# A change to a kernel

A Trainium2 kernel in raw Bass. Each change is traced through the code before it is run; then its result is given, and at the end why.

## The inputs

From the reference program:

~~~python
kernel_name = 'mk_prb_d2_jaxref_r4_91a37f'
~~~

The reference program's inputs, by name, type and shape:

~~~text
L0_attn_x: float32 [1, 4096, 256]
L0_attn_Wq: float32 [1024, 256]
L0_attn_Wk: float32 [1024, 256]
L0_attn_Wv: float32 [1024, 256]
L0_attn_Wo: float32 [256, 1024]
L0_attn_Wg: float32 [16, 256]
L0_attn_Wb: float32 [16, 256]
L0_attn_cq_w: float32 [1024, 1, 4]
L0_attn_cq_b: float32 [1024]
L0_attn_ck_w: float32 [1024, 1, 4]
L0_attn_ck_b: float32 [1024]
L0_attn_cv_w: float32 [1024, 1, 4]
L0_attn_cv_b: float32 [1024]
L0_ffn_router_w: float32 [16, 256]
L0_ffn_router_bias: float32 [16]
L0_ffn_up_proj: float32 [16, 256, 128]
L0_ffn_gate_proj: float32 [16, 256, 128]
L0_ffn_down_proj: float32 [16, 128, 256]
L0_ffn_sh_gate: float32 [256, 256]
L0_ffn_sh_up: float32 [256, 256]
L0_ffn_sh_down: float32 [256, 256]
L1_attn_Wq: float32 [256, 256]
L1_attn_bq: float32 [256]
L1_attn_Wk: float32 [256, 256]
L1_attn_bk: float32 [256]
L1_attn_Wv: float32 [256, 256]
L1_attn_bv: float32 [256]
L1_attn_Wo: float32 [256, 256]
L1_attn_bo: float32 [256]
L1_ffn_router_prob: float32 [4, 512, 4]
L1_ffn_norm_w: float32 [256]
L1_ffn_norm_b: float32 [256]
L1_ffn_q_w: float32 [256, 256]
L1_ffn_q_b: float32 [256]
L1_ffn_k_w: float32 [256, 256]
L1_ffn_k_b: float32 [256]
L1_ffn_v_w: float32 [256, 256]
L1_ffn_v_b: float32 [256]
L1_ffn_o_w: float32 [256, 256]
L1_ffn_o_b: float32 [256]
~~~

## The kernel

This version passes the check below. Parts that the changes do not touch are left out, as marked.

~~~python
from contextlib import ExitStack
import numpy as np
import concourse.bass as bass
from concourse import mybir
F32 = mybir.dt.float32
F16 = mybir.dt.float16
U32 = mybir.dt.uint32
ALU = mybir.AluOpType
ACT = mybir.ActivationFunctionType
AX = mybir.AxisListType
P = 128
T = 4096
D = 256
KC = D // P
NT = T // P
BLK = 512
NB = T // BLK
H0, KD = 16, 64
NPAIR = H0 * KD // P
C = 64
NCH = T // C
CPB = BLK // C
LEVELS = 6
TAPS = 4
NE, HID = 16, 128
# ... lines 26 to 37 left out
def shape_constants():
    p = np.arange(P)
    half, s = p // C, p % C
    t = np.arange(C)
# ... lines 42 to 74 left out
    at = 0
    for name, a in parts.items():
        CONST_COLS[name] = (at, at + a.shape[1])
        at += a.shape[1]
# ... lines 79 to 85 left out
def looped(nc, eng, count):
    return nc.Fori(0, count, engines=[eng.engine], hint_back_edge=True)
# ... lines 88 to 90 left out
    for (sem, _), value in zip(waits, values):
        eng.wait_ge(sem, value)
def phase_norm_router(nc, g, ctx):
    def sb(name, shape, dt=F32):
        return ctx.enter_context(nc.sbuf_tensor(name, shape, dt))
    def ps(name, shape):
        return ctx.enter_context(nc.psum_tensor(name, shape, F32))
    sems = []
    def sem(name):
        sems.append(ctx.enter_context(nc.semaphore(name)))
        return sems[-1]
    G = BLK // P
    x_all = sb("x_all", [P, NT, D])
    stats = sb("stats", [P, G, 6])
    mean_var = sb("mean_var", [P, G, 2])
    var_eps = sb("var_eps", [P, G])
# ... lines 107 to 115 stand in the diff
    top_f = sb("top_f", [P, G, 2])
    gap = sb("gap", [P, G])
    gap_e = sb("gap_e", [P, G])
    total = sb("total", [P, G])
    share = sb("share", [P, G])
    chosen = [sb(f"chosen{k}", [P, NT, NE]) for k in range(TOPK)]
    both = sb("both", [P, NT, NE])
    tile_sum = sb("tile_sum", [NT, NE])
    sum_before = sb("sum_before", [NT, NT, NE])
    n_tok = sb("n_tok", [NE, 1])
    above = sb("above", [NE, NT])
    n_tile = sb("n_tile", [NE, 1])
    n_tile_b = sb("n_tile_b", [NE, P])
# ... lines 129 to 132 left out
    late = sb("late_const", [P, CONSTANTS.shape[1] - EARLY_COLS])
    def late_c(name):
        return late[:, CONST_COLS[name][0] - EARLY_COLS:CONST_COLS[name][1] - EARLY_COLS]
    z_gates = sb("z_gates", [P, NCH, 2 * NPAIR])
    log_decay = sb("log_decay", [P, NCH, NPAIR])
    CPT = P // NPAIR
    sums_t = sb("sums_t", [P, NCH // CPT, P])
    z_abs = sb("z_abs", [P, NCH, NPAIR])
    z_exp = sb("z_exp", [P, NCH, NPAIR])
    z_ln = sb("z_ln", [P, NCH, NPAIR])
    b_exp = sb("b_exp", [P, NCH, NPAIR])
    p_xt = [ps(f"p_xt{n}", [P, 512]) for n in range(G)]
    p_logits = ps("p_logits", [P, 512])
# ... lines 146 to 152 stand in the diff
    logit_d, top_d, at_d, gap_d, gap_e_d = (sem(s) for s in ("logit_d", "top_d", "at_d", "gap_d", "gap_e_d"))
    wt_d, chosen_d, both_d = (sem(s) for s in ("wt_d", "chosen_d", "both_d"))
    tile_sum_d, tile_sum_s, sum_before_d, n_tok_d, n_tok_s, above_d, n_tile_d, n_tile_b_d = (
        sem(s) for s in ("tile_sum_d", "tile_sum_s", "sum_before_d", "n_tok_d", "n_tok_s", "above_d", "n_tile_d", "n_tile_b_d"))
    last_tile_d, last_tile_s, done_by_d, owner_d, owner_s, slot_mm, picked_d, slot_d, slot_s = (
        sem(s) for s in ("last_tile_d", "last_tile_s", "done_by_d", "owner_d", "owner_s", "slot_mm", "picked_d", "slot_d", "slot_s"))
    tail_v, tail_a = sem("tail_v"), sem("tail_a")
    cum_d, rows_d, sums_out = sem("cum_d"), sem("rows_d"), sem("sums_out")
    g.used_sems = sems
# ... lines 162 to 173 stand in the diff
        for dst, src in g.proj_loads:
            sp.dma_start(dst, src).then_inc(g.proj_in, 16)
        for dst, src in g.expert_loads:
            sp.dma_start(dst, src).then_inc(g.experts_in, 16)
        sp.wait_ge(tail_v, 6)
        for q in range(NCH // CPT):
            for h in range(2):
                sp.dma_start(g.sums_d[q * CPT:(q + 1) * CPT, h, :].rearrange("c (n t) -> c n t", t=C),
                             sums_t[:, q, h * C:(h + 1) * C]).then_inc(sums_out, 16)
        sp.wait_ge(rows_out, 16 * NB)
        sp.wait_ge(sums_out, 16 * 2 * (NCH // CPT))
# ... lines 185 to 192 stand in the diff
                v.bn_stats(stats[:, r, :], x_all[:, bass.ds(i * G + r, 1), :].rearrange("p a d -> p (a d)")).then_inc(stats_d, 1)
            for r in range(G):
                wait_apart(dve, g, (stats_d, i * G + (r + 1)))
                v.bn_aggr(mean_var[:, r, :], stats[:, r, :]).then_inc(mean_d, 1)
        def normalise(i):
            dve.wait_ge(rstd_d, i + 1)
            dve.wait_ge(xt_d, i * G)
            dve.wait_ge(rows_out, i * 16)
            for r in range(G):
                v.tensor_scalar(xn[:, r, :], x_all[:, bass.ds(i * G + r, 1), :].rearrange("p a d -> p (a d)"),
# ... lines 203 to 209 stand in the diff
            for r in range(G):
                v.max(top[:, r, :], logits[:, r, :]).then_inc(top_d, 1)
            dve.wait_ge(top_d, i * G + G)
            v.tensor_tensor(gap[:], top[:, :, 1], top[:, :, 0], ALU.subtract).then_inc(gap_d, 1)
            for r in range(G):
                v.max_index(top_at[:, r, :], top[:, r, :], logits[:, r, :]).then_inc(at_d, 1)
            dve.wait_ge(at_d, i * G + G)
            v.tensor_copy(top_f[:], top_at[:, :, 0:2]).then_inc(wt_d, 1)
            dve.wait_ge(gap_e_d, i + 1)
            v.tensor_scalar(total[:], gap_e[:], 1.0, None, ALU.add).then_inc(wt_d, 1)
            dve.wait_ge(wt_d, i * 5 + 2)
            v.reciprocal(share[:], total[:]).then_inc(wt_d, 1)
            dve.wait_ge(wt_d, i * 5 + 3)
            v.tensor_scalar(g.weight[:, bass.ds(i * G, G), 0], share[:], 0.5, None, ALU.mult).then_inc(wt_d, 1)
            dve.wait_ge(wt_d, i * 5 + 4)
            v.tensor_tensor(g.weight[:, bass.ds(i * G, G), 1], g.weight[:, bass.ds(i * G, G), 0], gap_e[:], ALU.mult).then_inc(wt_d, 1)
            for r in range(G):
                for k in range(TOPK):
                    v.tensor_scalar(chosen[k][:, bass.ds(i * G + r, 1), :].rearrange("p a e -> p (a e)"), g.c("iota"), top_f[:, r, k:k + 1], None,
# ... lines 229 to 239 stand in the diff
        v.tensor_tensor(both[:], chosen[0][:], chosen[1][:], ALU.add).then_inc(both_d, 1)
        zg, zb = z_gates[:, :, 0:NPAIR], z_gates[:, :, NPAIR:]
        dve.wait_ge(z_d, NB)
        v.scalar_tensor_tensor(z_abs[:], zg, -1.0, zg, ALU.mult, ALU.max).then_inc(tail_v, 1)
        dve.wait_ge(tail_a, 2)
        v.scalar_tensor_tensor(log_decay[:], zg, 0.0, z_ln[:], ALU.min, ALU.subtract).then_inc(tail_v, 1)
        dve.wait_ge(tail_a, 3)
        v.tensor_scalar(b_exp[:], b_exp[:], 1.0, None, ALU.add).then_inc(tail_v, 1)
        dve.wait_ge(tail_v, 3)
        v.reciprocal(g.beta[:], b_exp[:]).then_inc(tail_v, 1)
        def slots():
            dve.wait_ge(late_in, 32)
            dve.wait_ge(tile_sum_d, 1)
            v.tensor_copy(tile_sum[:], p_logits[0:NT, 0:NE]).then_inc(tile_sum_s, 1)
# ... lines 254 to 257 left out
            v.tensor_copy(n_tok[:], p_gates[0:NE, 0:1]).then_inc(n_tok_s, 1)
# ... lines 259 to 265 left out
            v.tensor_copy(last_tile[:], p_gates[0:NE, 4:5]).then_inc(last_tile_s, 1)
# ... lines 267 to 277 left out
            v.tensor_scalar(g.owner[:], p_gates[:, 8:8 + SLOT_TILES], NE - 1.0, None, ALU.min).then_inc(owner_s, 1)
# ... lines 279 to 284 left out
    def _(pool):
        po = nc.gpsimd
        po.memset(g.minus_half[:], -0.5).then_inc(eps_d, 1)
        with looped(nc, pool, NB) as i:
            wait_apart(pool, g, (xn_d, i * G), (mean_d, i * G + G))
            po.tensor_scalar(var_eps[:], mean_var[:, :, 1], EPS, None, ALU.add).then_inc(eps_d, 1)
            pool.wait_ge(eps_d, i + 2)
            po.tensor_tensor(rstd[:], var_eps[:], spread(g.minus_half[:], [P, G]), ALU.pow).then_inc(rstd_d, 1)
            wait_apart(pool, g, (stage_d, i * G + G))
            po.tensor_copy(g.xn_t[:, :, bass.ds(i * BLK, BLK)].rearrange("p c (r t) -> p c r t", r=G),
                           xn_t[:].rearrange("p r c t -> p c r t")).then_inc(kept_d, 1)
    @block.scalar
    def _(act):
        a = nc.scalar
        def stage(i):
            act.wait_ge(lin_d, i)
            act.wait_ge(kept_d, i)
            act.wait_ge(xn_d, i * G + G)
            for r in range(G):
                act.wait_ge(xt_d, i * G + (r + 1))
# ... lines 305 to 312 stand in the diff
        stage(0)
        with looped(nc, act, NB - 1) as i:
            exponential(i)
            stage(i + 1)
        exponential(NB - 1)
        act.wait_ge(tail_v, 1)
        a.activation(z_exp[:], z_abs[:], ACT.Exp, scale=-1.0).then_inc(tail_a, 1)
        act.wait_ge(tail_a, 1)
        a.activation(z_ln[:], z_exp[:], ACT.Ln, bias=1.0).then_inc(tail_a, 1)
        a.activation(b_exp[:], z_gates[:, :, NPAIR:], ACT.Exp, scale=-1.0).then_inc(tail_a, 1)
    @block.tensor
    def _(pe):
        te = nc.tensor
        pe.wait_ge(w_in, 48)
        pe.wait_ge(g.const_in, 16)
        def products(i):
            pe.wait_ge(stage_d, i * G)
            for r in range(G):
                pe.wait_ge(xn_d, i * G + (r + 1))
                for c in range(KC):
                    last = te.transpose(p_xt[r][:, c * P:(c + 1) * P], xn[:, r, c * P:(c + 1) * P], g.c("eye"))
                last.then_inc(xt_d, 1)
            pe.wait_ge(logit_d, i)
            pe.wait_ge(z_d, i)
# ... lines 337 to 360 stand in the diff
            te.matmul(p_slot[:], ones[0:NT, :], sum_before[:].rearrange("p r e -> p (r e)"), start=False, stop=False)
            pe.wait_ge(n_tile_d, 1)
            te.matmul(p_gates[0:NE, 4:5], late_c("experts_up_to")[0:NE, :], n_tile[:], start=True, stop=True).then_inc(last_tile_d, 1)
            pe.wait_ge(n_tile_b_d, 1)
            te.matmul(p_slot[:], n_tile_b[:], late_c("slots_before")[0:NE, :], start=False, stop=True).then_inc(slot_mm, 1)
            pe.wait_ge(done_by_d, 1)
            te.matmul(p_gates[:, 8:8 + SLOT_TILES], ones[0:NE, :], done_by[:], start=True, stop=True).then_inc(owner_d, 1)
        products(0)
        with looped(nc, pe, NB - 1) as i:
            products(i + 1)
        slots()
        pe.wait_ge(tail_v, 2)
        te.matmul(p_cum[:], g.c("running"), log_decay[:].rearrange("p c n -> p (c n)"), start=True, stop=True).then_inc(cum_d, 1)
# ... lines 374 to 377 left out
def phase_projections(nc, g, ctx):
    def sb(name, shape, dt=F32):
        return ctx.enter_context(nc.sbuf_tensor(name, shape, dt))
    sems = []
    def sem(name):
        sems.append(ctx.enter_context(nc.semaphore(name)))
        return sems[-1]
# ... lines 385 to 387 left out
    RING = 4
# ... lines 389 to 393 left out
    CPH = HB // (2 * C)
# ... lines 395 to 419 left out
    def _(sp):
        sp.dma_start(conv_w[:], g.given["conv_w"][:, :, :, :]).then_inc(conv_in, 16)
        sp.dma_start(conv_b[:], g.given["conv_b"][:, :, :]).then_inc(conv_in, 16)
        def store(n, p, h):
            sp.dma_start(g.couples_d["kqv"[n]][h * CPH:(h + 1) * CPH, :, p, :].rearrange("c k t -> k c t"),
                         conv_of(n, p)[:, h * HB:(h + 1) * HB].rearrange("k (c t) -> k c t", t=2 * C)).then_inc(stored[n], 16)
# ... lines 426 to 441 left out
    def _(pe):
        te = nc.tensor
# ... lines 444 to 451 left out
        for j, n, p in groups():
            for b in range(NB):
                u = j * NB + b
                if u >= RING:
                    pe.wait_ge(raw_d, u + 1 - RING)
                for c in range(KC):
                    last = te.matmul(p_proj[u % RING][:], g.proj_w_sb[:, n, c, p * P:(p + 1) * P], g.xn_t[:, c, b * BLK:(b + 1) * BLK],
# ... lines 459 to 463 left out
    def _(act):
# ... lines 465 to 483 left out
        for j, n, p in groups():
            for b in range(NB):
                u = j * NB + b
# ... lines 487 to 495 left out
                a.activation(raw[:, j % 2, HALO + b * BLK:HALO + (b + 1) * BLK], p_proj[u % RING][:], ACT.Copy).then_inc(raw_d, 1)
# ... lines 497 to 505 left out
    def _(dve):
# ... lines 507 to 512 left out
        def taps(j, n, p, h):
            dve.wait_ge(raw_d, j * NB + (h + 1) * (NB // HALVES))
# ... lines 515 to 538 left out
def phase_delta(nc, g, ctx):
    def sb(name, shape, dt=F32):
        return ctx.enter_context(nc.sbuf_tensor(name, shape, dt))
    def ps(name):
        return ctx.enter_context(nc.psum_tensor(name, [P, NPAIR, C], F32))
    sems = []
    def sem(name):
        sems.append(ctx.enter_context(nc.semaphore("d_" + name)))
        return sems[-1]
    def sem2(name):
        return [sem(f"{name}{x}") for x in range(2)]
    W = [P, NPAIR, C]
# ... lines 551 to 554 left out
    k_t, q_t, v_t = (sb(n, [P, 2, NPAIR, 2, C]) for n in ("k_t", "q_t", "v_t"))
    sums = sb("sums", [P, 2, NPAIR, C])
    wo = sb("wo", [P, NPAIR, D])
    diff = [sb(f"diff{x}", W) for x in range(2)]
    grow = sb("grow", [P, 4, NPAIR, C + 1])
    rel = sb("rel", [P, 4, NPAIR, C + 1])
    upper = [sb(f"upper{x}", W) for x in range(2)]
    k_g = sb("k_g", [P, 4, NPAIR, C])
    qk = sb("qk", [P, 4, NPAIR, C])
# ... lines 564 to 568 left out
    inv_fin = sb("inv_fin", [P, 4, NPAIR, C])
    k_row = sb("k_row", [P, 4, NPAIR, C])
# ... lines 571 to 575 left out
    o_t = sb("o_t", [P, 2, NPAIR, C])
# ... lines 577 to 595 left out
    def heads():
        for p in range(NPAIR):
            for h in range(2):
                yield p, slice(h * C, (h + 1) * C)
    def per_pair(t, c):
        return spread(t[:, bass.ds(c, 1), :].rearrange("p a n -> p (a n)").unsqueeze(2), W)
# ... lines 602 to 621 left out
    def couples(engine, one):
        for it in (-1, 0):
            one(fixed(engine, it), fixed(engine, it + 1), fixed(engine, it + 2))
        with looped(nc, engine, TRIPS) as i:
# ... lines 626 to 633 left out
    def _(sp):
        sp.dma_start(wo[:], g.given["wo_t"].rearrange("(n p) d -> p n d", p=P)).then_inc(wo_in, 16)
        def load(name, dst, n):
            src = g.couples_d[name][bass.ds(n.c, 1)].rearrange("a p n t -> p (a n) t")
            return sp.dma_start(dst[:, n.odd].rearrange("p n x t -> p n (x t)"), src)
        def load_keys(n):
            for x in range(2):
                for h in range(2):
                    sp.dma_start(sums[h * C:(h + 1) * C, x].rearrange("p n t -> p (n t)"),
                                 spread(g.sums_d[bass.ds(n.chunk[x], 1), h, :], [C, NPAIR * C])).then_inc(k_in[n.odd], 16)
            load("k", k_t, n).then_inc(k_in[n.odd], 16)
        def load_rows(n):
            if not n.first:
                sp.wait_ge(scattered[n.odd], n.emptied)
            sp.dma_start(rows[:, n.odd, :], g.xn_d[bass.ds(n.c * P, P), :]).then_inc(rows_in[n.odd], 16)
# ... lines 649 to 652 left out
        def one(post, pre, ahead):
            if ahead is None:
                return
            if post is not None:
                for x in range(2):
                    sp.wait_ge(row_d[x], post.now)
                    sp.wait_ge(kg_d[x], post.now)
                    sp.wait_ge(grow_d[x], post.now)
            if pre is not None:
                for x in range(2):
                    sp.wait_ge(diff_d[x], pre.now)
                    sp.wait_ge(grow_d[x], pre.now)
            load_keys(ahead)
            if post is not None:
                sp.wait_ge(res_d, post.ended[1])
            load("v", v_t, ahead).then_inc(v_in[ahead.odd], 16)
            if post is not None:
                sp.wait_ge(o_d, post.ended[1])
            load("q", q_t, ahead).then_inc(q_in[ahead.odd], 16)
            load_rows(ahead)
# ... lines 673 to 676 left out
    def _(pe):
        te = nc.tensor
# ... lines 679 to 738 left out
        def project(n, pairs):
# ... lines 740 to 742 left out
            for p in pairs:
                for x in range(2):
                    last = te.matmul(out[x * C:(x + 1) * C, 0:D], o_t[:, x, p, :], wo[:, p, :], start=p == 0, stop=p == NPAIR - 1)
# ... lines 746 to 794 left out
    def _(act):
# ... lines 796 to 813 left out
        def keep_residual(n, x):
            act.wait_ge(res_d, n.ended[x])
            a.activation(resid[:], p_a[:], ACT.Copy).then_inc(ress_d, 1)
        def keep_rows(n, x):
# ... lines 818 to 820 left out
            a.activation(k_row[:, n.ring[x]], p_pre[x][:], ACT.Copy).then_inc(rows_d[x], 1)
        def keep_outputs(n, x):
            act.wait_ge(proj_d, n.last)
            act.wait_ge(o_d, n.ended[x])
            a.activation(o_t[:, x], p_a[:], ACT.Copy).then_inc(ocp_d, 1)
        def one(post, pre, ahead):
            if post is not None:
                keep_residual(post, 0)
            if pre is not None:
                keep_rows(pre, 0)
                keep_rows(pre, 1)
            if post is not None:
                keep_outputs(post, 0)
            if post is not None:
                keep_residual(post, 1)
                keep_outputs(post, 1)
            if ahead is not None:
                for x in range(2):
                    grown(ahead, x)
                    related(ahead, x)
            if post is not None:
                act.wait_ge(proj_d, post.now)
                a.activation(g.attn_tok[:, bass.ds(post.c, 1), :].rearrange("p a d -> p (a d)"),
                             p_b[:].rearrange("p n t -> p (n t)")[:, 0:D], ACT.Copy).then_inc(tok_d, 1)
# ... lines 845 to 849 left out
    def _(dve):
# ... lines 851 to 855 left out
        def decays(n, x):
# ... lines 857 to 865 left out
            v.scalar_tensor_tensor(k_g[:, r], k_t[:, r // 2, :, r % 2, :], -1.0, grow[:, r, :, 0:C], ALU.mult, ALU.mult).then_inc(kg_d[x], 1)
# ... lines 867 to 901 left out
        def one(post, pre, ahead):
            if pre is not None:
                take_upper(pre, 0)
                take_upper(pre, 1)
                attention(pre, 0)
            if post is not None:
                take_updates(post, 0)
            if pre is not None:
                attention(pre, 1)
            if post is not None:
                take_state(post, 0)
            if pre is not None:
                mask_step(pre, 0, 1)
                mask_step(pre, 1, 1)
            for k in range(1, NL):
                if pre is not None:
                    for x in range(2):
                        add_low(pre, x, k)
                        add_up(pre, x, k)
                    if k == NL - 1 and ahead is not None:
                        decays(ahead, 0)
                    mask_step(pre, 0, k + 1)
                if post is not None and k in (1, 3):
                    (take_updates if k == 1 else take_state)(post, 1)
                if pre is not None:
                    mask_step(pre, 1, k + 1)
            if ahead is not None:
                decays(ahead, 1)
            if pre is not None:
                for x in range(2):
                    add_up(pre, x, NL)
# ... lines 933 to 936 left out
    def _(pool):
# ... lines 938 to 942 left out
        def decay_state(n, x):
            pool.wait_ge(state_d, n.ended[x])
            po.tensor_tensor(state_dec[:], state[:], spread(grow[:, n.ring[x], :, C:C + 1], W), ALU.mult).then_inc(sdec_d, 1)
        def scale_rel(n, x):
            pool.wait_ge(half_d[x], n.level[0])
            pool.wait_ge(rel_d[x], n.now)
            po.tensor_tensor(upper[x][:], rel[:, n.ring[x], :, 0:C], per_pair(g.beta, n.chunk[x]), ALU.mult).then_inc(relb_d[x], 1)
# ... lines 950 to 960 left out
        def decay_updates(n, x):
            pool.wait_ge(u_d, n.ended[x])
            po.tensor_tensor(u_dec[:], u[:], spread(rel[:, n.ring[x], :, C:C + 1], W), ALU.mult).then_inc(udec_d, 1)
# ... lines 964 to 968 left out
        def scatter(n):
            if not n.first:
                pool.wait_ge(scattered[n.odd], n.emptied)
            po.tensor_copy(place[:, n.odd, :], g.slot[:, bass.ds(n.c, 1), :].rearrange("p a k -> p (a k)")).then_inc(place_d, 1)
            wait_apart(pool, g, (place_d, n.now), (rows_in[n.odd], n.filled))
            for k in range(TOPK):
                po.indirect_dma_start(g.slots_d[:, :], bass.IndirectOffsetOnAxis(ap=place[:, n.odd, k:k + 1], axis=0),
                                      rows[:, n.odd, :], None).then_inc(scattered[n.odd], 16)
        def one(post, pre, ahead):
            if post is not None:
                decay_state(post, 0)
            if pre is not None:
                first_low(pre, 0)
                first_low(pre, 1)
            if post is not None:
                decay_updates(post, 0)
            if pre is not None:
                first_inverse(pre, 0)
                first_inverse(pre, 1)
            if pre is not None:
                grow_queries(pre, 0)
                grow_queries(pre, 1)
            if post is not None:
                decay_state(post, 1)
                decay_updates(post, 1)
                scatter(post)
            if ahead is not None:
                for x in range(2):
                    scale_rel(ahead, x)
# ... lines 998 to 1000 left out
def phase_experts(nc, g, ctx):
    def sb(name, shape, dt=F32):
        return ctx.enter_context(nc.sbuf_tensor(name, shape, dt))
    sems = []
    def sem(name):
        sems.append(ctx.enter_context(nc.semaphore("e_" + name)))
        return sems[-1]
    RING = 8
# ... lines 1009 to 1024 left out
    x_in = [sem(f"x_in{n}") for n in range(RING)]
# ... lines 1026 to 1028 left out
        sem(n) for n in ("xt", "xtc", "gu", "tanh", "silu", "glu", "ht", "htc", "dn", "y"))
# ... lines 1030 to 1035 left out
    def _(sp):
        def load(j):
            if j >= RING:
                sp.wait_ge(xt_d, j - RING + 1)
            sp.dma_start(x_tile[:, j % RING, :], g.slots_d[j * P:(j + 1) * P, :]).then_inc(x_in[j % RING], 16)
        for j in range(LEAD):
            load(j)
        pieces = [(down[:], g.given["down_w"].rearrange("e p d -> p e d"))]
        for c in range(KC):
            for half, w in ((slice(0, HID), "gate_p"), (slice(HID, 2 * HID), "up_w")):
                pieces.append((gate_up[:, c, :, half], g.given[w][:, c * P:(c + 1) * P, :].rearrange("e p h -> p e h")))
# ... lines 1047 to 1058 left out
    def _(pe):
        te = nc.tensor
        pe.wait_ge(g.experts_in, 16 * len(g.expert_loads))
        def shared_in(b):
            for u in range(2):
# ... lines 1064 to 1066 left out
                for p_n, w in ((p_gate, g.sh_gate_sb), (p_up, g.sh_up_sb)):
                    for c in range(KC):
                        last = te.matmul(p_n[u][:], w[:, c, u * P:(u + 1) * P], g.xn_t[:, c, b * BLK:(b + 1) * BLK], start=c == 0, stop=c == KC - 1)
# ... lines 1070 to 1081 left out
        for b in range(NB):
            if b + 1 < NB:
# ... lines 1084 to 1086 left out
        def one(x, gu, h, dn):
            if x is not None:
                if x >= 2:
                    pe.wait_ge(xtc_d, x - 1)
                pe.wait_ge(x_in[x % RING], (x // RING + 1) * 16)
                for c in range(KC):
                    last = te.transpose(p_x[x % 2][:, c * P:(c + 1) * P], x_tile[:, x % RING, c * P:(c + 1) * P], g.c("eye"))
                last.then_inc(xt_d, 1)
            if gu is not None:
                e = pe.value_load(g.owner[0:1, gu:gu + 1], min_val=0, max_val=NE - 1)
                pe.wait_ge(sglu_d, 2 * NB)
                if gu >= 2:
                    pe.wait_ge(glu_d, gu - 1)
                pe.wait_ge(xtc_d, gu + 1)
                for c in range(KC):
                    last = te.matmul(p_gu[gu % 2][:, 0:2 * HID], x_t[:, gu % 2, c, :], gate_up[:, c, bass.ds(e, 1), :].rearrange("p a n -> p (a n)"),
                                     start=c == 0, stop=c == KC - 1)
                last.then_inc(gu_d, 1)
            if h is not None:
                if h >= 2:
                    pe.wait_ge(htc_d, h - 1)
                pe.wait_ge(glu_d, h + 1)
                te.transpose(p_h[h % 2][:, 0:P], hidden[:, h % 2, :], g.c("eye")).then_inc(ht_d, 1)
            if dn is not None:
                e = pe.value_load(g.owner[0:1, dn:dn + 1], min_val=0, max_val=NE - 1)
                pe.wait_ge(sadd_d, 2 * NB)
                if dn >= 2:
                    pe.wait_ge(y_d, dn - 1)
                pe.wait_ge(htc_d, dn + 1)
                te.matmul(p_y[dn % 2][:, 0:D], hid_t[:, dn % 2, :], down[:, bass.ds(e, 1), :].rearrange("p a n -> p (a n)"),
                          start=True, stop=True).then_inc(dn_d, 1)
        staged(one)
    @block.scalar
    def _(act):
        a = nc.scalar
        for b in range(NB):
# ... lines 1123 to 1128 left out
        def one(x, gu, h, dn):
            if x is not None:
                if x >= 2:
                    act.wait_ge(gu_d, x - 1)
                act.wait_ge(xt_d, x + 1)
                a.activation(x_t[:, x % 2], p_x[x % 2][:, 0:D].rearrange("p (c t) -> p c t", c=KC), ACT.Copy).then_inc(xtc_d, 1)
            if gu is not None:
                if gu >= 2:
                    act.wait_ge(glu_d, gu - 1)
                act.wait_ge(gu_d, gu + 1)
                a.activation(act_h[:, gu % 2, :], p_gu[gu % 2][:, 0:HID], ACT.Tanh, scale=0.5).then_inc(tanh_d, 1)
            if dn is not None:
                if dn >= RING:
                    act.wait_ge(y_out[dn % RING], dn // RING * 16)
                act.wait_ge(dn_d, dn + 1)
                a.activation(y[:, dn % RING, :], p_y[dn % 2][:, 0:D], ACT.Copy).then_inc(y_d, 1)
        staged(one)
    @block.vector
    def _(dve):
# ... lines 1148 to 1163 left out
        for b in range(NB):
            if b + 1 < NB:
# ... lines 1166 to 1168 left out
        def one(x, gu, h, dn):
            if gu is not None:
                act_n = act_h[:, gu % 2, :]
                dve.wait_ge(tanh_d, gu + 1)
                v.scalar_tensor_tensor(act_n, act_n, 1.0, p_gu[gu % 2][:, 0:HID], ALU.add, ALU.mult).then_inc(silu_d, 1)
                if gu >= 2:
                    dve.wait_ge(ht_d, gu - 1)
                dve.wait_ge(silu_d, gu + 1)
                v.tensor_tensor(hidden[:, gu % 2, :], act_n, p_gu[gu % 2][:, HID:2 * HID], ALU.mult).then_inc(glu_d, 1)
            if h is not None:
                if h >= 2:
                    dve.wait_ge(dn_d, h - 1)
                dve.wait_ge(ht_d, h + 1)
                v.tensor_copy(hid_t[:, h % 2, :], p_h[h % 2][:, 0:P]).then_inc(htc_d, 1)
        staged(one)
def phase_second_norm(nc, g, ctx):
    def sb(name, shape, dt=F32):
        return ctx.enter_context(nc.sbuf_tensor(name, shape, dt))
    def ps(name):
        return ctx.enter_context(nc.psum_tensor(name, [P, 512], F32))
    sems = []
    def sem(name):
        sems.append(ctx.enter_context(nc.semaphore("s_" + name)))
        return sems[-1]
    NQK = 2 * KC
    x_in = sb("x_tile", [P, 2, D])
# ... lines 1195 to 1228 left out
    w_in, ready, pad_out = sem("w_in"), sem("ready"), sem("pad_out")
    cleared = sem("cleared")
    x_d = [sem(f"x_in{r}") for r in range(2)]
    routed_in = [sem(f"routed_in{r}") for r in range(2)]
    half_d, routed_d, x1_d, st1_d, mv1_d, ve1_d, rs1_d, xn1_d, st2_d, mv2_d, ve2_d, rs2_d, z_d = (
        sem(n) for n in ("half", "routed", "x1", "st1", "mv1", "ve1", "rs1", "xn1", "st2", "mv2", "ve2", "rs2", "z"))
    xnt_d, xns_d, zt_d, zs_d, kv_d, q_d, qk_d, v_d = (sem(n) for n in ("xnt", "xns", "zt", "zs", "kv", "q", "qk", "v"))
    kpre_d, vone_d, kmin_d, kexp_d, kf_d, sum_d, acc_d, qmin_d, qmax_d, qexp_d, qf_d = (
        sem(n) for n in ("kpre", "vone", "kmin", "kexp", "kf", "sum", "acc", "qmin", "qmax", "qexp", "qf"))
# ... lines 1238 to 1249 left out
    def steps(engine, one):
# ... lines 1251 to 1254 left out
        with looped(nc, engine, NT // 2 - 3) as i:
# ... lines 1256 to 1262 left out
    def _(sp):
        rows = "(c p) n -> p c n"
        for dst, src in ((kv_w[:], g.given["lin_kv_t"].rearrange(rows, p=P)), (q_w[:], g.given["lin_q_t"].rearrange(rows, p=P)),
                         (qk_w[:], g.given["nest_qk_t"].rearrange(rows, p=P)), (v_w[:], g.given["nest_v_t"].rearrange(rows, p=P)),
                         (kv_b[:], g.given["lin_kv_b"].partition_broadcast(P)), (v_b[:], g.given["nest_v_b"].partition_broadcast(P)),
                         (q_b[:], g.given["lin_q_b"][:, :]), (qk_b[:], g.given["nest_qk_b"][:, :]), (norm_wb[:], g.given["norm_wb"][:, :, :])):
            sp.dma_start(dst, src).then_inc(w_in, 16)
# ... lines 1270 to 1272 left out
        def load(n):
            sp.wait_ge(half_d, n.free)
            sp.dma_start(x_in[:, n.r, :], g.given["x"][bass.ds(n.t * P, P), :]).then_inc(x_d[n.r], 16)
        def one(ahead, a, b, c, d):
            if ahead is not None:
                load(ahead)
            if b is not None:
                wait_apart(sp, g, (base_d, b.t + 1))
                sp.dma_start(g.base_d[bass.ds(b.t * P, P), :], base[:, b.r, :]).then_inc(base_out[b.r], 16)
            if d is not None:
                wait_apart(sp, g, (qf_d, d.t + 1))
                sp.dma_start(g.lin_q_d[:, :, bass.ds(d.t * P, P)].rearrange("c p t -> p c t"), q_feat[:, d.r]).then_inc(q_out[d.r], 16)
                wait_apart(sp, g, (lo_d, d.t + 1))
                sp.dma_start(g.parts_d[:, :, bass.ds(d.t * P, P)].rearrange("n p t -> p n t"),
                             qk_parts[:, d.r].rearrange("p s n t -> p (s n) t")).then_inc(parts_out[d.r], 16)
# ... lines 1288 to 1295 left out
    def _(pool):
# ... lines 1297 to 1300 left out
        def fetch(t):
# ... lines 1302 to 1304 left out
            for k in range(TOPK):
                po.indirect_dma_start(share[:, r, k, :], None, g.y_d[:, :], bass.IndirectOffsetOnAxis(ap=g.slot[:, t, k:k + 1], axis=0)
# ... lines 1307 to 1327 left out
        for s in range(NT + 3):
# ... lines 1329 to 1335 left out
            if a is not None:
                root(a, 1, mv2_d, ve2_d, rs2_d, z_d)
# ... lines 1338 to 1341 left out
    def _(pe):
        te = nc.tensor
        pe.wait_ge(w_in, 16 * LOADS)
        def turn(b):
# ... lines 1346 to 1352 left out
            pe.wait_ge(z_d, t + 1)
# ... lines 1354 to 1390 left out
        def one(ahead, a, b, c, d):
            if d is not None:
                sums(d)
            if c is not None:
                linear(c)
                nested_values(c)
            if b is not None:
                turn(b)
            if c is not None:
                nested_queries_keys(c)
        steps(pe, one)
    @block.scalar
    def _(act):
# ... lines 1404 to 1411 left out
        def keep_turned(b):
# ... lines 1413 to 1415 left out
            a_.activation(xn1_t[:, r], p_xn[:, 0:D].rearrange("p (c t) -> p c t", c=KC), ACT.Copy).then_inc(xns_d, 1)
            wait_apart(act, g, (qk_d, b.free), (zt_d, t + 1))
            for c in range(KC):
                last = a_.activation(z_t[:, r, c, :], p_z[:, c * P:(c + 1) * P], ACT.Identity,
                                     bias=norm_t[:, 1, c, bass.ds(t, 1)], scale=norm_t[:, 0, c, bass.ds(t, 1)])
            last.then_inc(zs_d, 1)
        def high(n):
# ... lines 1423 to 1430 left out
            a_.activation(qk_parts[:, r, 0], qk_f[:, r], ACT.Copy).then_inc(hi_d, 1)
        def low(d):
            act.wait_ge(rest_d, d.t + 1)
            a_.activation(qk_parts[:, d.r, 1], qk_rest[:, d.r], ACT.Copy).then_inc(lo_d, 1)
        def one(ahead, a, b, c, d):
            if c is not None:
                key_exp(c)
            if d is not None:
                low(d)
            if c is not None:
                query_exp(c)
            if b is not None:
                keep_turned(b)
            if c is not None:
                high(c)
        steps(act, one)
    @block.vector
    def _(dve):
        v = nc.vector
        dve.wait_ge(w_in, 16 * LOADS)
# ... lines 1451 to 1459 left out
        def residual(a):
# ... lines 1461 to 1463 left out
            v.tensor_tensor(x1[:, r, :], x_in[:, r, :], g.attn_tok[:, bass.ds(t, 1), :].rearrange("p a d -> p (a d)"), ALU.add).then_inc(half_d, 1)
            dve.wait_ge(routed_in[r], a.uses * 32 + 32)
            for k, (done, ready) in enumerate(((half_d, routed_d), (routed_d, x1_d))):
                dve.wait_ge(done, t + 1)
                v.scalar_tensor_tensor(x1[:, r, :], share[:, r, k, :], g.weight[:, bass.ds(t, 1), k], x1[:, r, :], ALU.mult, ALU.add).then_inc(ready, 1)
# ... lines 1469 to 1481 left out
        def nested(a):
# ... lines 1483 to 1485 left out
            v.tensor_scalar(z[:, r, :], xn1[:, r, :], mean_var[:, r, 1, 0:1], rstd[:, r, 1:2], ALU.subtract, ALU.mult).then_inc(z_d, 1)
# ... lines 1487 to 1505 left out
        def values(n):
            t = n.t
            dve.wait_ge(v_d, t + 1)
            v.tensor_tensor(g.v_one[:, bass.ds(t, 1), :, 0:3:2, :].rearrange("p a n h d -> p (a n) h d"),
# ... lines 1510 to 1517 left out
        def one(ahead, a, b, c, d):
            if a is not None:
                residual(a)
            if d is not None:
                sums(d)
            if c is not None:
                keys_values(c)
            if a is not None:
                normed(a)
            if c is not None:
                queries(c)
            if a is not None:
                nested(a)
            if c is not None:
                values(c)
        steps(dve, one)
def phase_attention(nc, g, ctx):
    def sb(name, shape, dt=F32):
        return ctx.enter_context(nc.sbuf_tensor(name, shape, dt))
    sems = []
    def sem(name):
        sems.append(ctx.enter_context(nc.semaphore("a_" + name)))
        return sems[-1]
# ... lines 1541 to 1547 left out
    HALF = P // 2
# ... lines 1549 to 1578 left out
    nest_ob = sb("nest_ob", [P, KC, NB, D])
    bias = sb("bias", [P, D])
    nest_b = sb("nest_b", [P, D])
    bias_b = sb("bias_b", [P, NB, D])
# ... lines 1583 to 1588 left out
    w_in, cleared, ready = sem("w_in"), sem("cleared"), sem("ready")
# ... lines 1590 to 1592 left out
        sem(n) for n in ("s", "exp", "pv", "mm", "red", "max", "neg", "row", "rowc"))
    o_d, num_d, inv_d, attn_d = sem("o"), sem("num"), sem("inv"), sem("attn")
    lq_in, base_in, dens_d, dene_d, denr_d, nums_d, lin_d, fin_d, bb_d, out_d, out_out = (
        sem(n) for n in ("lq_in", "base_in", "dens", "dene", "denr", "nums", "lin", "fin", "bb", "out", "out_out"))
    LOADS = 6
    READY = 3 * NB + sum(D >> (b * EX // NB) < D for b in range(NB)) + 2 * KC
# ... lines 1599 to 1601 left out
    def blocks(engine, one):
        one(0, None)
        with looped(nc, engine, NB - 1) as i:
# ... lines 1605 to 1613 left out
    def _(sp):
        def load_queries(b, p):
            for hh in range(2):
                c, at = place(2 * p + hh)
                for n, part in enumerate((0, 0, 1)):
                    sp.dma_start(queries[n * DF:(n + 1) * DF, p, hh, :],
                                 g.parts_d[part * 2 * KC + c, at:at + DF, bass.ds(b * BLK, BLK)]).then_inc(q_in[p], 16)
        for p in range(HP):
            load_queries(0, p)
            for h in (2 * p, 2 * p + 1):
                c, at = place(h)
                for n, part in enumerate((0, 1, 0)):
                    sp.dma_start(keys[n * DF:(n + 1) * DF, h, :], g.parts_d[part * 2 * KC + KC + c, at:at + DF, 0:T]).then_inc(keys_in[p], 16)
            if p == 0:
                for dst, src in ((lin_o[:], g.given["lin_o_t"].rearrange("(c p) n -> p c n", p=P)),
                                 (nest_o[:], g.given["nest_o_t"].rearrange("(c p) n -> p c n", p=P)),
                                 (bias[:], g.given["lin_o_b"].partition_broadcast(P)), (nest_b[:], g.given["nest_o_b"].partition_broadcast(P))):
                    sp.dma_start(dst, src).then_inc(w_in, 16)
        def store(b):
            sp.wait_ge(out_d, b * SUB + SUB)
            sp.dma_start(g.out[bass.ds(b * BLK, BLK), :].rearrange("(s p) d -> p s d", p=P), out[:]).then_inc(out_out, 16)
        def one(b, before):
            sp.wait_ge(nums_d, b * KC)
            sp.dma_start(lin_q[:], g.lin_q_d[:, :, bass.ds(b * BLK, BLK)].rearrange("c p t -> p c t")).then_inc(lq_in, 16)
            for p in range(HP):
                sp.wait_ge(s_d, (b * HP + p + 1) * NKT)
                load_queries(b + 1, p)
                if p == 0:
                    if before is not None:
                        store(before)
                    sp.wait_ge(out_d, b * SUB)
                    sp.dma_start(base[:], g.base_d[bass.ds(b * BLK, BLK), :].rearrange("(s p) d -> p s d", p=P)).then_inc(base_in, 16)
        blocks(sp, one)
        store(NB - 1)
        sp.wait_ge(out_out, 16 * NB)
    @block.gpsimd
    def _(pool):
# ... lines 1651 to 1655 left out
        pool.wait_ge(w_in, 64)
        pool.wait_ge(cleared, 3)
        keep = g.c("keep").rearrange("p (c e) -> p c e", c=KC)
        for b in range(NB):
            e = b * EX // NB
# ... lines 1661 to 1670 left out
        def normalise(n, p):
            for hh in range(2):
                c, at = place(2 * p + hh)
# ... lines 1674 to 1676 left out
                po.tensor_tensor(attn[at:at + DF, c, :], o_num[DEN[hh], :], o_inv[DEN[hh], :], ALU.mult).then_inc(attn_d, 1)
        def one(b, before):
            for p in range(HP):
                if p == 0:
                    if before is not None:
                        normalise(before * HP + (HP - 1), HP - 1)
                    pool.wait_ge(attn_d, b * HF)
                    pool.wait_ge(base_in, b * 16 + 16)
                    po.tensor_tensor(base[:], base[:], spread(bias_b[:, bass.ds(b, 1), :], [P, SUB, D]), ALU.add).then_inc(bb_d, 1)
                    pool.wait_ge(bb_d, b + 1)
                    pool.wait_ge(fin_d, b * SUB)
                else:
                    normalise(b * HP + (p - 1), p - 1)
        blocks(pool, one)
        normalise(NB * HP - 1, HP - 1)
    @block.tensor
    def _(pe):
        te = nc.tensor
        def max_product(n, p, k):
# ... lines 1696 to 1698 left out
            for x in range(2):
                at = sub * P + x * HALF
                last = te.matmul(p_m[k % 2][x * HALF:(x + 1) * HALF, :], queries[0:ROW, p, hh, at:at + HALF],
# ... lines 1702 to 1719 left out
        def final(b, s):
# ... lines 1721 to 1726 left out
            for c in range(KC):
                last = te.matmul(p_f[:, 0:D], attn[:, c, s * P:(s + 1) * P], nest_ob[:, c, bass.ds(b, 1), :].rearrange("p a d -> p (a d)"),
# ... lines 1729 to 1740 left out
        def one(b, before):
            for p in range(HP):
# ... lines 1743 to 1746 left out
                for j in range(NKT):
                    pe.wait_ge(exp_d, n * NKT + (j - 1) if before is not None or p > 0 or j > 0 else 0)
                    for hh in range(2):
                        for x in range(2):
                            at = j * P + x * HALF
                            last = te.matmul(p_s[j % 2][x * HALF:(x + 1) * HALF, hh, :], keys[0:KR, 2 * p + hh, at:at + HALF], queries[0:KR, p, hh, :],
# ... lines 1753 to 1791 left out
        for hh in range(2):
            values(NB * HP - 1, HP - 1, NKT - 1, hh)
        for s in range(SUB):
            final(NB - 1, s)
    @block.scalar
    def _(act):
        a = nc.scalar
        def copy_rows(n, p):
            act.wait_ge(row_d, n + 1)
            for hh in range(2):
                a.activation(queries[ROW:KR, p, hh, :], p_f[ROW_AT[hh]:ROW_AT[hh] + 1, :], ACT.Copy).then_inc(rowc_d, 1)
        copy_rows(0, 0)
        def take_nums(n):
            act.wait_ge(attn_d, n * 2)
            act.wait_ge(o_d, n + 1)
            for hh in range(2):
                a.activation(o_num[DEN[hh], :], o_raw[NUM[hh], :], ACT.Copy).then_inc(num_d, 1)
        def one(b, before):
            for p in range(HP):
                n = b * HP + p
                for j in range(NKT):
                    act.wait_ge(pv_d, n * NKT + (j - 1) if before is not None or p > 0 or j > 0 else 0)
                    act.wait_ge(s_d, n * NKT + (j + 1))
                    a.activation(prob[:, j % 2], p_s[j % 2][:], ACT.Exp, scale=SCORE_SCALE).then_inc(exp_d, 1)
                    if j == 1 and p > 0:
                        take_nums(b * HP + (p - 1))
                    elif j == 1 and before is not None:
                        take_nums(before * HP + (HP - 1))
                    if j == NKT - 2:
                        copy_rows(n + 1, (p + 1) % HP)
        blocks(act, one)
        take_nums(NB * HP - 1)
    @block.vector
    def _(dve):
# ... lines 1826 to 1893 left out
        last = NB * HP - 1
# ... lines 1895 to 1897 left out
        for s in range(SUB):
            add_base(NB - 1, s)
# ... lines 1900 to 1908 left out
def build(nc, shapes):
    g = Shared()
    g.given = {name: nc.dram_tensor(name, shape, F32, kind="ExternalInput").ap() for name, shape in shapes.items()}
    g.const_d = g.given["constants"]
    g.out = nc.dram_tensor("out", (T, D), F32, kind="ExternalOutput").ap()
    g.couples_d = {n: nc.dram_tensor(f"{n}_d", (NCH // 2, P, NPAIR, 2 * C), F32, kind="Internal").ap() for n in "kqv"}
    g.sums_d = nc.dram_tensor("sums_d", (NCH, 2, NPAIR * C), F32, kind="Internal").ap()
# ... lines 1916 to 1921 left out
    with ExitStack() as whole:
        def sb(name, shape, dt=F32):
            return whole.enter_context(nc.sbuf_tensor(name, shape, dt))
        until_norm = whole.enter_context(ExitStack())
        g.xn_t = until_norm.enter_context(nc.sbuf_tensor("xn_t_all", [P, KC, T], F32, side="right"))
# ... lines 1927 to 1938 left out
        with ExitStack() as until_sum:
            def sb3(name, shape):
                return until_sum.enter_context(nc.sbuf_tensor(name, shape, F32))
# ... lines 1942 to 1944 left out
            g.expert_loads = [(g.sh_gate_sb[:], g.given["sh_gate_t"].rearrange(rows, p=P)), (g.sh_up_sb[:], g.given["sh_up_t"].rearrange(rows, p=P)),
                              (g.sh_down_sb[:], g.given["sh_down_t"].rearrange(rows, p=P))]
            with nc.sbuf_tensor("proj_w_sb", [P, 3, KC, H0 * KD], F32) as g.proj_w_sb:
                g.proj_loads = [(g.proj_w_sb[:, n], g.given[w].rearrange(rows, p=P)) for n, w in enumerate(("wk_t", "wq_t", "wv_t"))]
# ... lines 1949 to 1969 left out
def lay_out(inputs):
    a = {k: np.asarray(v) for k, v in inputs.items()}
    out = {"x": a["L0_attn_x"][0], "constants": CONSTANTS}
    out["router_wt"] = a["L0_ffn_router_w"].T
# ... lines 1974 to 1976 left out
    out["gate_wt"] = np.concatenate([wg.transpose(2, 1, 0), wb.transpose(2, 1, 0)], 2)
# ... lines 1978 to 2006 left out
~~~

## The check

Each version is built for the chip and then run in the instruction-level simulator with its race detector on. The run must end, and the outputs must be finite and agree with the reference within bounds. A version can fail by a data race, a semaphore race, a deadlock, NaN or inf, wrong values, a read of memory that it has not written, or a refusal by the build. The simulator fills memory that was never written with NaN and refuses most reads of bytes that still belong to an earlier tile. The race detector takes semaphore waits and drains, with what follows from them, as order. Queue order serves between TensorE's matmuls and transposes, except in the row-tile case below; on another engine it does not order a compute instruction's write after an earlier compute instruction's read, whatever the distance. It also counts as data races, when nothing orders them, two engines on one PSUM bank and 32-partition quadrant, reads included; two matmuls from different row tiles of one tiling mode into one bank and quadrant; and two Pool instructions in which different Q7 cores both read or both write the same 16 partitions, the cores being counted from each operand's start partition. A wait on an engine's compute instruction covers its earlier compute instructions. Most reads of SBUF or PSUM bytes last written under another tensor's name are refused, padding included.

## Change 1, to the kernel above

~~~diff
--- before.py
+++ after.py
@@ -107,9 +107,10 @@
     rstd = sb("rstd", [P, G])
     xn = sb("xn", [P, G, D])
     xn_t = sb("xn_t", [P, G, KC, P])
-    router_w = sb("router_w", [P, KC, NE])
     router_b = sb("router_b", [P, NE])
-    gate_w = sb("gate_w", [P, KC, 2, 2 * NPAIR])
+    GATES = 2 * NPAIR
+    WIDE = NE + 2 * GATES
+    lin_w = sb("lin_w", [P, KC, WIDE])
     logits = sb("logits", [P, G, NE])
     top = sb("top", [P, G, 8])
     top_at = sb("top_at", [P, G, 8], U32)
@@ -146,7 +147,7 @@
     p_gates = ps("p_gates", [P, 512])
     p_slot = ps("p_slot", [P, 512])
     p_cum = ps("p_cum", [P, 512])
-    x_in, w_in, rows_out = sem("x_in"), sem("w_in"), sem("rows_out")
+    x_first, x_in, w_in, rows_out = sem("x_first"), sem("x_in"), sem("w_in"), sem("rows_out")
     late_in = sem("late_in")
     stats_d, mean_d, eps_d, rstd_d, xn_d = (sem(s) for s in ("stats_d", "mean_d", "eps_d", "rstd_d", "xn_d"))
     xt_d, stage_d, kept_d, lin_d, z_d = (sem(s) for s in ("xt_d", "stage_d", "kept_d", "lin_d", "z_d"))
@@ -162,12 +163,15 @@
     block = ctx.enter_context(nc.Block())
     @block.sync
     def _(sp):
+        def load_x(q):
+            return sp.dma_start(x_all[:, q * 8:(q + 1) * 8, :], g.given["x"].rearrange("(t p) d -> p t d", p=P)[:, q * 8:(q + 1) * 8, :])
+        load_x(0).then_inc(x_first, 16)
         sp.dma_start(g.const[:], g.const_d[:, 0:EARLY_COLS]).then_inc(g.const_in, 16)
-        sp.dma_start(router_w[:], g.given["router_wt"].rearrange("(c p) e -> p c e", p=P)).then_inc(w_in, 16)
+        sp.dma_start(lin_w[:, :, 0:NE], g.given["router_wt"].rearrange("(c p) e -> p c e", p=P)).then_inc(w_in, 16)
         sp.dma_start(router_b[:], g.given["router_bias"].partition_broadcast(P)).then_inc(w_in, 16)
-        sp.dma_start(gate_w[:], g.given["gate_wt"].rearrange("(c p) h n -> p c h n", p=P)).then_inc(w_in, 16)
-        for q in range(4):
-            sp.dma_start(x_all[:, q * 8:(q + 1) * 8, :], g.given["x"].rearrange("(t p) d -> p t d", p=P)[:, q * 8:(q + 1) * 8, :]).then_inc(x_in, 16)
+        sp.dma_start(lin_w[:, :, NE:], g.given["gate_wt"].rearrange("(c p) h n -> p c (h n)", p=P)).then_inc(w_in, 16)
+        for q in range(1, 4):
+            load_x(q).then_inc(x_in, 16)
         wide = CONST_COLS["slots_before"][0]
         sp.dma_start(late[:, 0:wide - EARLY_COLS], g.const_d[:, EARLY_COLS:wide]).then_inc(late_in, 16)
         sp.dma_start(late[0:NT, wide - EARLY_COLS:], g.const_d[0:NT, wide:]).then_inc(late_in, 16)
@@ -185,8 +189,7 @@
     @block.vector
     def _(dve):
         v = nc.vector
-        dve.wait_ge(x_in, 64)
-        dve.wait_ge(w_in, 48)
+        dve.wait_ge(x_first, 16)
         dve.wait_ge(g.const_in, 16)
         def statistics(i):
             for r in range(G):
@@ -203,7 +206,7 @@
                                 mean_var[:, r, 0:1], rstd[:, r:r + 1], ALU.subtract, ALU.mult).then_inc(xn_d, 1)
         def add_bias(i):
             dve.wait_ge(lin_d, i + 1)
-            v.tensor_tensor(logits[:], p_logits[:, 0:G * NE].rearrange("p (r e) -> p r e", r=G),
+            v.tensor_tensor(logits[:], p_logits[:, 0:G * WIDE].rearrange("p (r e) -> p r e", r=G)[:, :, 0:NE],
                             spread(router_b[:].unsqueeze(1), [P, G, NE]), ALU.add).then_inc(logit_d, 1)
         def route(i):
             wait_apart(dve, g, (logit_d, i + 1))
@@ -229,11 +232,16 @@
                                     ALU.is_equal).then_inc(chosen_d, 1)
         statistics(0)
         normalise(0)
-        with looped(nc, dve, NB - 1) as i:
+        dve.wait_ge(w_in, 48)
+        def one(i):
             statistics(i + 1)
             add_bias(i)
             normalise(i + 1)
             route(i)
+        one(0)
+        dve.wait_ge(x_in, 48)
+        with looped(nc, dve, NB - 2) as i:
+            one(i + 1)
         add_bias(NB - 1)
         route(NB - 1)
         dve.wait_ge(chosen_d, NT * TOPK)
@@ -305,8 +313,13 @@
                 a.activation(xn_t[:, r], p_xt[r][:, 0:D].rearrange("p (c t) -> p c t", c=KC), ACT.Copy).then_inc(stage_d, 1)
             act.dma_start(g.xn_d[bass.ds(i * BLK, BLK), :].rearrange("(r p) d -> p r d", p=P), xn[:]).then_inc(rows_out, 16)
             act.wait_ge(lin_d, i + 1)
-            a.activation(z_gates[:, bass.ds(i * CPB, CPB), :], p_gates[:, 0:CPB * 2 * NPAIR].rearrange("p (c n) -> p c n", c=CPB),
-                         ACT.Copy).then_inc(z_d, 1)
+            act.wait_ge(logit_d, i + 1)
+            for q in range(P // C):
+                for h in range(2):
+                    at = NE + h * GATES
+                    last = a.activation(z_gates[h * C:(h + 1) * C, bass.ds(i * CPB, CPB), :].rearrange("p (r q) n -> p r q n", r=G)[:, :, q, :],
+                                        p_logits[q * C:(q + 1) * C, 0:G * WIDE].rearrange("p (r e) -> p r e", r=G)[:, :, at:at + GATES], ACT.Copy)
+            last.then_inc(z_d, 1)
         def exponential(i):
             act.wait_ge(gap_d, i + 1)
             a.activation(gap_e[:], gap[:], ACT.Exp).then_inc(gap_e_d, 1)
@@ -337,24 +350,18 @@
             for r in range(G):
                 pe.wait_ge(stage_d, i * G + (r + 1))
                 for c in range(KC):
-                    te.matmul(p_logits[:, r * NE:(r + 1) * NE], xn_t[:, r, c, :], router_w[:, c, :], start=c == 0, stop=c == KC - 1)
-                for q in range(P // C):
-                    at = (r * (P // C) + q) * 2 * NPAIR
-                    for h in range(2):
-                        for c in range(KC):
-                            last = te.matmul(p_gates[h * C:(h + 1) * C, at:at + 2 * NPAIR], xn_t[:, r, c, q * C:(q + 1) * C],
-                                             gate_w[:, c, h, :], start=c == 0, stop=c == KC - 1)
+                    last = te.matmul(p_logits[:, r * WIDE:(r + 1) * WIDE], xn_t[:, r, c, :], lin_w[:, c, :], start=c == 0, stop=c == KC - 1)
             last.then_inc(lin_d, 1)
         def slots():
             ones = late_c("ones")
             pe.wait_ge(late_in, 32)
             pe.wait_ge(both_d, 1)
             pe.wait_ge(logit_d, NB)
+            pe.wait_ge(z_d, NB)
             for e in range(NE):
                 last = te.matmul(p_logits[0:NT, e:e + 1], both[:, :, e], ones[:, 0:1], start=True, stop=True)
             last.then_inc(tile_sum_d, 1)
             te.matmul(p_slot[:], late_c("before"), both[:].rearrange("p r e -> p (r e)"), start=True, stop=False)
-            pe.wait_ge(z_d, NB)
             pe.wait_ge(tile_sum_s, 1)
             te.matmul(p_gates[0:NE, 0:1], tile_sum[:], ones[0:NT, 0:1], start=True, stop=True).then_inc(n_tok_d, 1)
             pe.wait_ge(sum_before_d, 1)
~~~

### Trace

1. The hunks, in order.
- Hunk 1: `router_w` and `gate_w` give way to `lin_w` [128, 2, 48]; NPAIR = 8, GATES = 16, WIDE = 16 + 32 = 48.
- Hunk 2: new semaphore `x_first`.
- Hunk 3 (SP): x chunk 0 (tiles 0..7) is loaded first on `x_first`; router and gate weights go to `lin_w[:, :, 0:16]` and `lin_w[:, :, 16:48]` on `w_in`; chunks 1..3 on `x_in`.
- Hunk 4 (DVE): the opening waits on `x_in` 64 and `w_in` 48 become `x_first` 16.
- Hunk 5 (DVE): `add_bias` reads `p_logits` with stride 48 per r.
- Hunk 6 (DVE): `w_in` 48 after `normalise(0)`; trip 0 peeled; `x_in` 48 after it; loop of NB − 2.
- Hunk 7 (ACT): `stage` gains a wait on `logit_d` i + 1; four copies from `p_logits` into `z_gates`; one increment of `z_d`.
- Hunk 8 (PE): one matmul group per r into `p_logits`; the `p_gates` matmuls of `products` go; `z_d` NB is waited on earlier in `slots`.

2. The loads. `w_in` gets three DMAs (router weights, bias, gate weights): 48, the full count, as PE and DVE wait. `x_in` gets three: 48. `x_first` gets one: 16. The Trainium skill, DMA: Bandwidth & Descriptors, warns that a partial count on a shared semaphore can be filled by another DMA; all three waits here are full counts. The two `lin_w` writes cover columns 0:16 and 16:48 for both c, disjoint and complete, so PE's read of `lin_w[:, c, :]` after `w_in` 48 meets written bytes only. `gate_wt` is indexed (d, h, n) with n = 16, so `(h n)` = 32 matches.

3. Is x read before it lands? G = 4. `statistics(0)` and `normalise(0)` read tiles 0..3; `one(0)` runs `statistics(1)`, `normalise(1)` on tiles 4..7, all inside chunk 0. Tiles 8..11 are first read by `one(1)`, behind `dve.wait_ge(x_in, 48)`. The loop runs i = 0..5, that is `one(1)`..`one(6)`, ending at `statistics(7)`, tiles 28..31; then `add_bias(7)`. Every block 0..7 is covered once. `router_b` is first read in `add_bias(0)`, after `dve.wait_ge(w_in, 48)`.

4. The matmuls. Output columns r·48..r·48 + 48, at most 192 of 512: one bank. For r = 0: c = 0 with `start`, c = 1 accumulates; then r = 1 with `start`. The Trainium skill, PSUM — Partial Sum Buffer, states that a starting matmul clears the bits of the bank, not the data, and that matmuls start and complete in program order. Group r is finished before group r + 1 starts, so no partial sum is lost. All use K = 128, one row tile. Overwriting for block i is behind `logit_d` i and `z_d` i, which cover both readers of block i − 1.

5. Two readers of one bank: can DVE's `add_bias` and ACT's copies overlap on `p_logits`? ACT's copies of block i follow `act.wait_ge(logit_d, i + 1)`, incremented by DVE's read. DVE's next read waits `lin_d` i + 2, which PE gives only after `z_d` i + 1. The order per block is PE write, DVE read, ACT read, PE write. `z_d` rides on the last of the four copies, and a wait on it covers the earlier three.

6. Does the new wait close a cycle? ACT order: `stage(0)`, `exponential(0)`, `stage(1)`, ... `stage(0)` needs `logit_d` 1. DVE reaches `add_bias(0)` after `statistics(1)`, whose printed waits are on `stats_d` only; `add_bias(0)` needs `lin_d` 1, which needs `stage_d` 4, given by ACT before the new wait. So `logit_d` 1 arrives. Then `normalise(1)` needs `rstd_d` 2 from Pool (needs `xn_d` 4, `mean_d` 8, and earlier `stage_d` 4), `xt_d` 4 and `rows_out` 16, whose DMA ACT issued before the new wait. `route(0)` needs `gap_e_d` 1 from `exponential(0)`, reached once `stage(0)` ends. Trip 3: `stage(3)` needs `logit_d` 4, from `add_bias(3)` in `one(3)`; before it DVE needs `gap_e_d` 3 from `exponential(2)`, which precedes `stage(3)` on ACT. Last: `stage(7)` needs `logit_d` 8 from `add_bias(7)`, after `route(6)`, which needs `exponential(6)`, earlier on ACT. No cycle.

7. The values in `z_gates`. Old: `p_gates[h·64 + s, (r·2 + q)·16 + n]` = token (r, q·64 + s) times `gate_w[:, h, n]`, copied to `z_gates[h·64 + s, i·8 + 2r + q, n]`. New: the destination `(r q)` with r = 4 gives q = 2, chunk 2r + q, partitions h·64 + s; the source is partition q·64 + s, column r·48 + 16 + h·16 + n, the same product. Both shapes are [64, 4, 16]. The four (q, h) cases fill all 128 partitions and 8 chunks, disjointly, so neighbouring copies share no bytes. `add_bias` reads columns r·48 + 0..15, the router part.

8. Are the copies legal? For (q, h) = (0, 1) and (1, 0) ACT reads partitions 0..63 and writes 64..127, or the reverse. The Trainium skill, SBUF — State Buffer, gives each operand its own start address, takes partitions from dim 0 and gives the instruction one channel count. Here each operand has its own start, 0 or 64, with 64 channels, and the later steps (48 and 32 elements) stay within the row. The destination carries `bass.ds(i * CPB, CPB)`, a register value inside the loop, split by `rearrange` and then indexed by the constant q; the offset is i·128 + q·16 elements, fp32-aligned. How the builder treats that form is not printed.

9. `slots` on PE. Its first matmuls write `p_logits[0:32, 0:16]`, now a bank ACT also reads. They follow `logit_d` 8 and the moved `pe.wait_ge(z_d, NB)`, so both last readers are done. DVE's read of `tile_sum` waits `tile_sum_d` 1 and takes only the 32 × 16 elements just written. The removed later `z_d` wait is subsumed by the earlier one.

10. `p_gates` is no longer filled by `products`. Can a read meet unwritten PSUM? The printed reads are `[0:NE, 0:1]`, `[0:NE, 4:5]` and `[:, 8:8 + SLOT_TILES]`; each equals the output of a `start=True` matmul in `slots`. The DVE waits before them are left out and unchanged. The removed matmul block held no waits, and `lin_d` still increments once per block.

11. The tail: DVE reads `z_gates` after `dve.wait_ge(z_d, NB)`; `z_d` reaches 8. ACT's `b_exp` read follows `tail_v` 1, which itself follows that wait. `x_first` joins `sems` through `sem`, like the others.

12. No fault follows from the printed lines. The riskiest new access is ACT's read of `p_logits`, a bank shared with DVE and PE; `act.wait_ge(logit_d, i + 1)` and the moved `pe.wait_ge(z_d, NB)` close it. The remaining doubt is the build's acceptance of the partition-shifted copies with a register offset. The forecast is a pass.

Verdict before the run: it passes the check (chance of passing: 85 in 100).

### Result

The version passed the check.

## Why change 1 passed

A near version failed with a data race:

~~~text
PsumBankConflict: PSUM bank conflict (core 0): Activation READ(p_logits) and the earlier DVE READ(p_logits) both use PSUM bank 4, partitions 0-31, and nothing orders them: the earlier instruction is DVE instruction #21 and engine Activation is only synchronized with DVE instructions through #12.
Prior Instruction I-140 : DVE TensorTensor wait:S[lin_d]>=1 out=[dt.float32@logits_set:[[64, 128], [1, 64]]] in=[dt.float32@p_logits_set:[[512, 128], [48, 4], [1, 16]], dt.float32@router_b_set:[[16, 128], [0, 4], [1, 16]]] op=AluOpType.add  update:S[logit_d]++1
[cut]
~~~

From that version to this one:

~~~diff
--- before.py
+++ after.py
@@ -314,4 +314,5 @@
             act.dma_start(g.xn_d[bass.ds(i * BLK, BLK), :].rearrange("(r p) d -> p r d", p=P), xn[:]).then_inc(rows_out, 16)
             act.wait_ge(lin_d, i + 1)
+            act.wait_ge(logit_d, i + 1)
             for q in range(P // C):
                 for h in range(2):
~~~

The change moves the gate products into `p_logits`, so one PSUM bank now has two reading engines: DVE in `add_bias` and ACT in the four copies of `stage`. Both wait `lin_d` i + 1, so that wait alone releases them together. Their columns are disjoint (0..15 and 16..47 of each 48), which does not help. The check counts two engines on one bank and quadrant as a race, reads included. The Trainium skill, PSUM — Partial Sum Buffer, reports the same collision on trn2 for a ScalarE read against a VectorE read, disjoint columns included.

`act.wait_ge(logit_d, i + 1)` keeps it right, because `add_bias` increments `logit_d`. The near version lacks only that line. Its message names I-140, the DVE read of `p_logits` with pattern `[48, 4], [1, 16]`, waiting `lin_d`>=1 and updating `logit_d`. It conflicts with an Activation read on bank 4, partitions 0-31, likely a q = 0 copy of `stage(0)`, which reads partitions 0..63.

The reverse order is closed through PE. The next DVE read waits `lin_d`, and PE gives that only after `pe.wait_ge(z_d, i)`. Before the change ACT read `p_gates`, a separate PSUM tensor. The pass is the simulator's; the chip was not run.

The trace in hindsight. The forecast was right. Step 5 decided it: it named the two readers of `p_logits` and the wait on `logit_d` i + 1, the line whose absence produced the near version's bank conflict.

The numbers of step 8 recount correctly (8·16 = 128, 2·16 = 32, WIDE = 48).

The result settles the doubt of steps 8 and 12: the build accepts the partition-shifted copies with a register offset. Step 10 rested on left-out DVE waits, and step 2 on the shape of `gate_wt`, which the removed `gate_w` tile and its load imply.

To carry over. When merging matmul outputs puts a second engine's read into a PSUM bank, check that a semaphore orders the two readers in both directions, even where their columns are disjoint. A shared wait on the matmul orders each reader after PE, not after the other reader.
